# A change to a kernel

A Trainium2 kernel in raw Bass for eight cores. Each change is traced through the code before it is run; then its result is given, and at the end why.

## The inputs

From the reference program:

~~~python
kernel_name = 'mk_conv_preact_d2_conv_nhwc192_fe9032'
_drawn_inputs = setup_inputs
def setup_inputs(seed: int = 0):
    np.random.seed(seed)
    _w = jnp.asarray
    def _rec_inputs():
        import jax
        import jax.numpy as jnp
        _gk = jax.random.key(seed)
        x = -0.0003482 + 1 * jax.random.normal(jax.random.fold_in(_gk, 1), (4, 128, 192, 192), jnp.float32)
        return x
    x = _rec_inputs()
    def _L0_conv_setup():
        import jax, jax.numpy as jnp
        import numpy as np
        K_SIZE = 7
        key = jax.random.key(seed)
        k0, k1, k2, k3 = jax.random.split(key, 4)
        B, C, H, W = (4, 128, 192, 192)
        O, K = (128, K_SIZE)
        x = jax.random.normal(k0, (B, C, H, W), dtype=jnp.float32)
        offsets = jax.random.normal(k1, (B, K, H, W), dtype=jnp.float32) * 0.5
        tumor_center = jax.random.uniform(k2, (B, 2), dtype=jnp.float32) * H
        kernel_w = jax.random.normal(k3, (O * K, C), dtype=jnp.float32) / np.sqrt(C)
        kernel_b = jnp.zeros((O * K,), dtype=jnp.float32)
        return {'x': x, 'offsets': offsets, 'tumor_center': tumor_center, 'kernel_w': kernel_w, 'kernel_b': kernel_b}
    _L0_conv_all = _L0_conv_setup()
    _L0_conv_in = {k: v for k, v in _L0_conv_all.items() if k in ('offsets', 'tumor_center', 'kernel_w', 'kernel_b', )}
    del _L0_conv_all
    def _L1_conv_setup():
        import jax, jax.numpy as jnp
        import numpy as np
        K_SIZE = 7
        key = jax.random.key(seed)
        k0, k1, k2, k3 = jax.random.split(key, 4)
        B, C, H, W = (4, 128, 192, 192)
        O, K = (128, K_SIZE)
        x = jax.random.normal(k0, (B, C, H, W), dtype=jnp.float32)
        offsets = jax.random.normal(k1, (B, K, H, W), dtype=jnp.float32) * 0.5
        tumor_center = jax.random.uniform(k2, (B, 2), dtype=jnp.float32) * H
        kernel_w = jax.random.normal(k3, (O * K, C), dtype=jnp.float32) / np.sqrt(C)
        kernel_b = jnp.zeros((O * K,), dtype=jnp.float32)
        return {'x': x, 'offsets': offsets, 'tumor_center': tumor_center, 'kernel_w': kernel_w, 'kernel_b': kernel_b}
    _L1_conv_all = _L1_conv_setup()
    _L1_conv_in = {k: v for k, v in _L1_conv_all.items() if k in ('offsets', 'tumor_center', 'kernel_w', 'kernel_b', )}
    del _L1_conv_all
    return {
        "x": x,
        "L0_conv_offsets": _L0_conv_in["offsets"],
        "L0_conv_tumor_center": _L0_conv_in["tumor_center"],
        "L0_conv_kernel_w": _L0_conv_in["kernel_w"],
        "L0_conv_kernel_b": _L0_conv_in["kernel_b"],
        "L1_conv_offsets": _L1_conv_in["offsets"],
        "L1_conv_tumor_center": _L1_conv_in["tumor_center"],
        "L1_conv_kernel_w": _L1_conv_in["kernel_w"],
        "L1_conv_kernel_b": _L1_conv_in["kernel_b"],
    }
def setup_inputs(seed=0):
    import zlib
    import numpy as np
    out = dict(_drawn_inputs(seed))
    spreads = {'L0_conv_kernel_b': (0.0, 0.1), 'L1_conv_kernel_b': (0.0, 0.1)}
    factors = {}
    for name, (base, spread) in spreads.items():
        noise = np.random.default_rng([zlib.crc32(name.encode()), seed]).standard_normal(out[name].shape)
        drawn = base * np.exp(spread * noise) if base else spread * noise
        out[name] = jnp.asarray(drawn.astype(out[name].dtype))
    for name, factor in factors.items():
        out[name] = (out[name] * factor).astype(out[name].dtype)
    return out
~~~

## The kernel

This version passes the check below.

~~~python
from contextlib import ExitStack
import concourse.bass as bass
from concourse import mybir
F32 = mybir.dt.float32
F32R = mybir.dt.float32r
BF16 = mybir.dt.bfloat16
ALU = mybir.AluOpType
ACT = mybir.ActivationFunctionType
AX = mybir.AxisListType
CORES = 8
C = 128
TAPS = 7
ALL_GROUPS = 32
EPS = 1e-5
LAYERS = 2
ORDER = "00001001001100100111000011111111"
BATCHES = (((0, 1), ()), ((2,), ()), ((3,), ()), ((4,), (0, 1)), ((5, 6), ()),
           ((7,), (2, 3)), ((8, 9), (4,)), ((10, 11), (5, 6, 7)), ((12, 13, 14, 15), ()), ((), (8, 9, 10, 11)),
           ((), (12, 13, 14, 15)))
HI0_SLOTS = (-1, -1, 0, 0, 2, 3, 3, 4, 4, 6, 6, 9, 12, 14, 14, 16)
SQUARE0_SLOTS = (-1, -1, -1, 0, 1, 2, 3, 5, 7, 8, 10, 11, 12, 13, 15, 16)
SQUARE1_SLOTS = (1, 2, 3, 5, 6, 8, 9, 11, 17, 19, 19, 20, 23, 24, 24, 25)
HI1_ON_ACT = (14,)
HI1_AHEAD = 2
HI_RING = (6, 4)
LO_RING = 4
S_RING = 2
SPREAD = (0.5, 0.75)
ADD_BY_DMA = tuple(range(14))
DMA_ADD_BEHIND = 3
Y_RING = 4
W0_AFTER, W1_AFTER = 1, 2
WARM_UP = (14, 14)
W1_SLOT = 2
S_BANKS = 3
Z_BANKS = 2
UNITS = 2
STEPS = ("mean", "squared mean", "variance", "guarded variance", "inverse", "mean W 1", "kept inverse", "bias of s",
         "correction", "std", "beta")
WINDOW = 7
GAPS = 4
class Plan:
    def __init__(self, groups):
        self.jobs = [(int(layer), ORDER[:p].count(layer)) for p, layer in enumerate(ORDER)]
        assert sorted(self.jobs) == [(layer, g) for layer in range(LAYERS) for g in range(groups)]
        self.slot = {job: p for p, job in enumerate(self.jobs)}
        self.chain_of, self.column, self.chains, columns = {}, {}, [], 0
        for n, batch in enumerate(BATCHES):
            batch_jobs = [(layer, g) for layer in range(LAYERS) for g in batch[layer]]
            for job in batch_jobs:
                self.chain_of[job], self.column[job] = n, columns
                columns += 1
            first = min(self.slot[job] for job in batch_jobs)
            fed = max(max(HI0_SLOTS[g], SQUARE0_SLOTS[g]) if layer == 0 else SQUARE1_SLOTS[g]
                      for layer, g in batch_jobs)
            fed = max(fed, first - 1 - WINDOW)
            if n > 1:
                fed = max(fed, self.chains[-1][2][-1] // GAPS)
            start, gaps = GAPS * (fed + 1), GAPS * (first - fed - 1)
            assert n == 0 or fed < first - 1
            share = SPREAD[gaps > GAPS] * gaps / len(STEPS)
            self.chains.append((fed, first, [start + int(share * i) for i in range(len(STEPS))]))
        self.columns = columns
        self.act = {p: [] for p in range(-1, len(self.jobs))}
        for p, work in self.act.items():
            work += [("hi", 1, g) for g in HI1_ON_ACT if self.slot[1, g] == p + HI1_AHEAD]
            work += [("hi", 0, g) for g in range(groups) if HI0_SLOTS[g] == p]
            work += [("square", 0, g) for g in range(groups) if g > 0 and SQUARE0_SLOTS[g] == p]
            work += [("square", 1, g) for g in range(groups) if SQUARE1_SLOTS[g] == p]
        self.roots = {(p, i): [] for p in range(len(self.jobs)) for i in range(2)}
        for n, (_, first, gaps) in enumerate(self.chains):
            if n > 0:
                p = gaps[STEPS.index("guarded variance")] // GAPS
                self.roots[(p + 1, 0) if p + 1 < first else (p, 1)].append(n)
    def count(self, kind, layer, g):
        done = 0
        for p in sorted(self.act):
            for k, l, i in self.act[p]:
                done += k == kind
                if (k, l, i) == (kind, layer, g):
                    return done
        raise KeyError((kind, layer, g))
def build(nc, x, w0, b0, w1, b1, out):
    GROUPS, _, N = x.shape
    COUNT = C * N
    S_COLS = N // S_BANKS
    UNIT = N // UNITS
    Z_COLS = UNIT // Z_BANKS
    plan = Plan(GROUPS)
    jobs, slot, chains = plan.jobs, plan.slot, plan.chains
    assert UNITS == 2 and max(S_COLS, Z_COLS) <= 512 and S_COLS * S_BANKS == Z_COLS * Z_BANKS * UNITS == N
    ctx = ExitStack()
    with ctx:
        def sb(name, shape, dt=F32):
            return ctx.enter_context(nc.sbuf_tensor(name, shape, dt))
        def sem(name):
            return ctx.enter_context(nc.semaphore(name))
        x_sb = sb("x_sb", [C, GROUPS, N])
        x_hi = [sb(f"x_hi{l}", [C, HI_RING[l], N], F32R) for l in range(LAYERS)]
        x_lo = sb("x_lo", [C, LO_RING, N], F32R)
        s_sb = sb("s_sb", [C, S_RING, N])
        y_sb = sb("y_sb", [C, Y_RING, N])
        act_junk = sb("act_junk", [C, 2, N], BF16)
        dve_junk = sb("dve_junk", [C, N], BF16)
        x_sums = sb("x_sums", [C, 2, GROUPS])
        y_sum = sb("y_sum", [C, UNITS, GROUPS])
        x1_squares = sb("x1_squares", [C, GROUPS])
        mean = sb("mean", [C, plan.columns])
        squared_mean = sb("squared_mean", [C, plan.columns])
        mean_w = sb("mean_w", [C, plan.columns])
        var = sb("var", [C, plan.columns])
        squared_root = sb("squared_root", [C, plan.columns])
        root = sb("root", [C, plan.columns])
        inv_var = sb("inv_var", [C, plan.columns])
        s_bias = sb("s_bias", [C, plan.columns])
        beta = sb("beta", [C, plan.columns])
        w_in = sb("w_in", [C, LAYERS, TAPS * C])
        b_in = sb("b_in", [C, LAYERS, TAPS])
        w_sum = sb("w_sum", [C, LAYERS, C])
        w_row = sb("w_row", [C, LAYERS])
        b_sum = sb("b_sum", [C, LAYERS])
        wt1 = sb("wt1", [C, C])
        wt_hi = sb("wt_hi", [C, LAYERS, C], F32R)
        wt_lo = sb("wt_lo", [C, LAYERS, C], F32R)
        ones = sb("ones", [C, 512], F32R)
        averaging = sb("averaging", [C, C])
        ident = sb("ident", [C, C])
        s_ps = ctx.enter_context(nc.psum_tensor("s_ps", [C, S_BANKS, 512], F32))
        z_ps = ctx.enter_context(nc.psum_tensor("z_ps", [C, UNITS, Z_BANKS, 512], F32))
        stat_ps = ctx.enter_context(nc.psum_tensor("stat_ps", [C, 512], F32))
        turned = (z_ps[:, 0, 0, 0:C], s_ps[:, S_BANKS - 1, S_COLS:S_COLS + C])
        names = ("var", "inverse", "correction", "std")
        chain_ps = stat_ps[:, 64:64 + len(names) * 16].rearrange("p (i k) -> p i k", k=16)
        x_loaded = [sem(f"x_loaded{g}") for g in range(GROUPS)]
        w_loaded = [sem(f"w_loaded{l}") for l in range(LAYERS)]
        stored = sem("stored")
        ident_ready = sem("ident_ready")
        consts_ready = sem("consts_ready")
        w_summed = [sem(f"w_summed{l}") for l in range(LAYERS)]
        w_turned = sem("w_turned")
        w_hi_ready = sem("w_hi_ready")
        w_ready = sem("w_ready")
        hi_ready = sem("hi_ready")
        hi1_ready = sem("hi1_ready")
        first_lo_ready = sem("first_lo_ready")
        lo_ready = sem("lo_ready")
        squared = sem("squared")
        first_squared = sem("first_squared")
        sums_ready = sem("sums_ready")
        s_ready = sem("s_ready")
        prod_ready = sem("prod_ready")
        y_ready = sem("y_ready")
        added = sem("added")
        y_added = [sem(f"y_added{g}") for g in ADD_BY_DMA]
        stat_ready = sem("stat_ready")
        step_done = sem("step_done")
        root_ready = sem("root_ready")
        def wait(e, s, value):
            if value > 0:
                e.wait_ge(s, value)
        def wait_step(e, n, name):
            e.wait_ge(step_done, len(STEPS) * n + STEPS.index(name) + 1)
        def span(n, layer=None):
            first = sum(len(groups) for batch in BATCHES[:n] for groups in batch)
            k0, k1 = (len(groups) for groups in BATCHES[n])
            at, end = {None: (0, k0 + k1), 0: (0, k0), 1: (k0, k0 + k1)}[layer]
            return slice(first + at, first + end), slice(at, end)
        def hi_of(layer, g):
            return x_hi[layer][:, g % HI_RING[layer]]
        def wait_hi(e, layer, g):
            if layer == 1 and g not in HI1_ON_ACT:
                e.wait_ge(hi1_ready, g + 1 - sum(i < g for i in HI1_ON_ACT))
            else:
                e.wait_ge(hi_ready, plan.count("hi", layer, g))
        def wait_hi_free(e, layer, g):
            if g >= HI_RING[layer]:
                e.wait_ge(prod_ready, UNITS * (slot[layer, g - HI_RING[layer]] + 1))
        def by_dma(p):
            layer, g = jobs[p]
            return layer == 1 and g in ADD_BY_DMA
        def added_count(p, a):
            return sum(1 if a == 0 and q == p else UNITS for q in range(p + 1) if not by_dma(q))
        def wait_z_free(e, p, a):
            if p >= 0 and by_dma(p):
                e.wait_ge(y_ready, UNITS * p + a + 1)
            elif p >= 0:
                e.wait_ge(added, added_count(p, a))
        def unit_of(tile, a):
            return tile[:, UNIT * a:UNIT * (a + 1)].rearrange("p (k n) -> p k n", k=Z_BANKS)
        block = ctx.enter_context(nc.Block())
        @block.sync
        def _(sp):
            def load_w(l, w, b):
                sp.dma_start(w_in[:, l], w.rearrange("(o k) c -> o (k c)", k=TAPS)).then_inc(w_loaded[l], 16)
                sp.dma_start(b_in[:, l], b.rearrange("(o k) -> o k", k=TAPS)).then_inc(w_loaded[l], 16)
            for g in range(GROUPS):
                sp.dma_start(x_sb[:, g], x[g]).then_inc(x_loaded[g], 16)
                if g == W0_AFTER:
                    load_w(0, w0, b0)
                if g == W1_AFTER:
                    load_w(1, w1, b1)
            for g in range(GROUPS - 1):
                if g in ADD_BY_DMA:
                    sp.wait_ge(y_added[g], 16)
                else:
                    sp.wait_ge(added, added_count(slot[1, g], 1))
                sp.dma_start(out[g], x_sb[:, g]).then_inc(stored, 16)
            last = GROUPS - 1
            for a in range(UNITS):
                part = slice(UNIT * a, UNIT * (a + 1))
                sp.wait_ge(added, added_count(slot[1, last], a))
                sp.dma_start(out[last][:, part], x_sb[:, last, part]).then_inc(stored, 16)
            sp.wait_ge(stored, 16 * (GROUPS + UNITS - 1))
        @block.scalar
        def _(act):
            def weights_hi(l):
                nc.scalar.activation(wt_hi[:, l], turned[l], ACT.Copy).then_inc(w_hi_ready, 1)
            def split_hi(layer, g):
                wait_hi_free(act, layer, g)
                if layer == 0:
                    act.wait_ge(x_loaded[g], 16)
                    nc.scalar.activation(hi_of(0, g), x_sb[:, g], ACT.Copy,
                                         accum_out=x_sums[:, 0, g:g + 1]).then_inc(hi_ready, 1)
                else:
                    act.wait_ge(added, added_count(slot[0, g], 1))
                    nc.scalar.activation(hi_of(1, g), x_sb[:, g], ACT.Copy).then_inc(hi_ready, 1)
            def square(layer, g):
                n = plan.count("square", layer, g)
                if layer == 0:
                    act.wait_ge(x_loaded[g], 16)
                else:
                    act.wait_ge(added, added_count(slot[0, g], 1))
                wait(act, squared, n - 2)
                to = x_sums[:, 1, g:g + 1] if layer == 0 else x1_squares[:, g:g + 1]
                nc.scalar.activation(act_junk[:, n % 2], x_sb[:, g], ACT.Square,
                                     accum_out=to).then_inc(squared, 1)
            def take_root(n):
                of, _ = span(n)
                wait_step(act, n, "guarded variance")
                nc.scalar.activation(root[:, of], var[:, of], ACT.Sqrt).then_inc(root_ready, 1)
                act.wait_ge(root_ready, 2 * n + 1)
                nc.scalar.activation(squared_root[:, of], root[:, of], ACT.Square).then_inc(root_ready, 1)
            def scale_sums(p):
                layer, g = jobs[p]
                column = plan.column[layer, g]
                wait_step(act, plan.chain_of[layer, g], "bias of s")
                act.wait_ge(sums_ready, p + 1)
                wait(act, y_ready, UNITS * (p + 1 - S_RING))
                nc.scalar.activation(s_sb[:, p % S_RING].rearrange("p (k n) -> p k n", k=S_BANKS),
                                     s_ps[:, :, 0:S_COLS], ACT.Identity, scale=inv_var[:, column:column + 1],
                                     bias=s_bias[:, column:column + 1]).then_inc(s_ready, 1)
            nc.scalar.preload_act_table(ACT.Sqrt)
            for kind, layer, g in plan.act[-1]:
                if kind == "hi":
                    split_hi(layer, g)
                else:
                    square(layer, g)
            act.wait_ge(w_turned, 1)
            weights_hi(0)
            take_root(0)
            for p in range(len(jobs)):
                if p == W1_SLOT:
                    act.wait_ge(sums_ready, p + 1)
                    nc.scalar.activation(wt1[:], turned[1], ACT.Copy).then_inc(w_hi_ready, 1)
                    weights_hi(1)
                scale_sums(p)
                for n in plan.roots[p, 0]:
                    take_root(n)
                for kind, layer, g in plan.act[p]:
                    if kind == "hi":
                        split_hi(layer, g)
                    else:
                        square(layer, g)
                for n in plan.roots[p, 1]:
                    take_root(n)
        @block.gpsimd
        def _(pool):
            nc.gpsimd.memset(ident[:], 0.0).then_inc(ident_ready, 1)
            pool.wait_ge(ident_ready, 1)
            nc.gpsimd.affine_select(out=ident[:], in_=ident[:], compare_op=ALU.not_equal, fill=1.0, base=0,
                                    pattern=[[-1, C]], channel_multiplier=1).then_inc(ident_ready, 1)
            def add_by_dma(p):
                g = jobs[p][1]
                pool.wait_ge(y_ready, UNITS * (p + 1))
                nc.gpsimd.dma_start(x_sb[:, g], y_sb[:, g % Y_RING], accum_op=ALU.add).then_inc(y_added[g], 16)
            for p, (layer, g) in enumerate(jobs):
                if p >= DMA_ADD_BEHIND and by_dma(p - DMA_ADD_BEHIND):
                    add_by_dma(p - DMA_ADD_BEHIND)
                ahead = p + 1
                if ahead < len(jobs) and jobs[ahead][0] == 1 and jobs[ahead][1] not in HI1_ON_ACT:
                    nxt = jobs[ahead][1]
                    pool.wait_ge(added, added_count(slot[0, nxt], 1))
                    wait_hi_free(pool, 1, nxt)
                    nc.gpsimd.tensor_scalar(hi_of(1, nxt), x_sb[:, nxt], 1.0, 0.0, ALU.mult,
                                            ALU.add).then_inc(hi1_ready, 1)
                if p == W1_SLOT + 1:
                    pool.wait_ge(w_hi_ready, LAYERS + 1)
                    nc.gpsimd.tensor_tensor(wt_lo[:, 1], wt1[:], wt_hi[:, 1].bitcast(F32),
                                            ALU.subtract).then_inc(w_ready, 1)
                if p == 0:
                    continue
                wait_hi(pool, layer, g)
                wait(pool, prod_ready, UNITS * (p + 1 - LO_RING))
                nc.gpsimd.tensor_tensor(x_lo[:, p % LO_RING], x_sb[:, g], hi_of(layer, g).bitcast(F32),
                                        ALU.subtract).then_inc(lo_ready, 1)
            for p in range(len(jobs) - DMA_ADD_BEHIND, len(jobs)):
                if by_dma(p):
                    add_by_dma(p)
        @block.tensor
        def _(pe):
            def turn_weights(l):
                pe.wait_ge(w_summed[l], 1)
                nc.tensor.transpose(turned[l], w_sum[:, l], ident[:]).then_inc(w_turned, 1)
            def add_channels(n):
                wait(pe, step_done, len(STEPS) * n)
                k = sum(len(groups) for groups in BATCHES[n])
                (_, at0), (_, at1) = span(n, 0), span(n, 1)
                mean_and_sq = stat_ps[:, 0:2 * k].rearrange("p (j g) -> p j g", j=2)
                for layer, groups in enumerate(BATCHES[n]):
                    for g in groups:
                        if (layer, g) == (0, 0):
                            pe.wait_ge(first_squared, 1)
                        else:
                            pe.wait_ge(squared, plan.count("square", layer, g))
                    if groups and layer == 0:
                        of = slice(groups[0], groups[-1] + 1)
                        pe.wait_ge(hi_ready, plan.count("hi", 0, groups[-1]))
                        mm = nc.tensor.matmul(mean_and_sq[:, :, at0], averaging[:], x_sums[:, :, of], start=True,
                                              stop=True)
                    if groups and layer == 1:
                        of = slice(groups[0], groups[-1] + 1)
                        pe.wait_ge(y_ready, UNITS * (slot[0, groups[-1]] + 1))
                        sums = (x_sums[:, 0, of], y_sum[:, 0, of], y_sum[:, 1, of])
                        for i, part in enumerate(sums):
                            nc.tensor.matmul(mean_and_sq[:, 0, at1], averaging[:], part, start=i == 0,
                                             stop=i == len(sums) - 1)
                        mm = nc.tensor.matmul(mean_and_sq[:, 1, at1], averaging[:], x1_squares[:, of], start=True,
                                              stop=True)
                mm.then_inc(stat_ready, 1)
            def channel_sums(p):
                layer, g = jobs[p]
                if p == 0:
                    pe.wait_ge(first_lo_ready, 1)
                else:
                    pe.wait_ge(lo_ready, p)
                wait_hi(pe, layer, g)
                wait(pe, s_ready, p)
                if p == W1_SLOT:
                    turn_weights(1)
                for part, tile in enumerate((hi_of(layer, g), x_lo[:, p % LO_RING])):
                    for k in range(S_BANKS):
                        mm = nc.tensor.matmul(s_ps[:, k, 0:S_COLS], ones[:, 0:C], tile[:, S_COLS * k:S_COLS * (k + 1)],
                                              start=part == 0, stop=part == 1)
                mm.then_inc(sums_ready, 1)
            def products(p, a):
                layer, g = jobs[p]
                hi, lo = hi_of(layer, g), x_lo[:, p % LO_RING]
                pe.wait_ge(w_ready, layer + 1)
                wait_z_free(pe, p - 1, a)
                terms = ((wt_hi, hi), (wt_hi, lo), (wt_lo, hi))
                for n, (wt, tile) in enumerate(terms):
                    for k in range(Z_BANKS):
                        mm = nc.tensor.matmul(z_ps[:, a, k, 0:Z_COLS], wt[:, layer], unit_of(tile, a)[:, k],
                                              start=n == 0, stop=n == len(terms) - 1)
                mm.then_inc(prod_ready, 1)
            def warm_up(count):
                for _ in range(count):
                    nc.tensor.matmul(z_ps[:, 1, 1], ones[:, 0:C], ones[:], start=True, stop=True)
            pe.wait_ge(consts_ready, 2)
            warm_up(WARM_UP[0])
            channel_sums(0)
            pe.wait_ge(ident_ready, 2)
            turn_weights(0)
            add_channels(0)
            for n, chain in enumerate(chains):
                if n > 0 and chain[0] < 0:
                    add_channels(n)
            warm_up(WARM_UP[1])
            for p in range(len(jobs)):
                products(p, 0)
                if p + 1 < len(jobs):
                    channel_sums(p + 1)
                products(p, 1)
                for n, chain in enumerate(chains):
                    if n > 0 and chain[0] == p:
                        add_channels(n)
        @block.vector
        def _(dve):
            def sum_taps(l):
                dve.wait_ge(w_loaded[l], 32)
                nc.vector.tensor_reduce(w_sum[:, l], w_in[:, l].rearrange("p (k c) -> p c k", k=TAPS), AX.X,
                                        ALU.add).then_inc(w_summed[l], 1)
                nc.vector.tensor_reduce(b_sum[:, l:l + 1], b_in[:, l], AX.X, ALU.add).then_inc(w_summed[l], 1)
                dve.wait_ge(w_summed[l], 1)
                nc.vector.tensor_reduce(w_row[:, l:l + 1], w_sum[:, l], AX.X, ALU.add).then_inc(w_summed[l], 1)
            def weights_lo():
                dve.wait_ge(w_hi_ready, 1)
                nc.vector.tensor_tensor(wt_lo[:, 0], turned[0], wt_hi[:, 0].bitcast(F32),
                                        ALU.subtract).then_inc(w_ready, 1)
            def step(n, i):
                name = STEPS[i]
                of, at = span(n)
                k = at.stop
                mean_ps, mean_sq = stat_ps[:, 0:k], stat_ps[:, k:2 * k]
                ps = {key: chain_ps[:, j, 0:k] for j, key in enumerate(names)}
                if name == "mean":
                    dve.wait_ge(stat_ready, n + 1)
                    op = nc.vector.tensor_copy(mean[:, of], mean_ps)
                if name == "squared mean":
                    wait_step(dve, n, "mean")
                    op = nc.vector.tensor_tensor(squared_mean[:, of], mean_ps, mean[:, of], ALU.mult)
                if name == "variance":
                    wait_step(dve, n, "squared mean")
                    op = nc.vector.tensor_tensor(ps["var"], mean_sq, squared_mean[:, of], ALU.subtract)
                if name == "guarded variance":
                    wait_step(dve, n, "variance")
                    op = nc.vector.tensor_scalar(var[:, of], ps["var"], 0.0, EPS, ALU.max, ALU.add)
                if name == "inverse":
                    wait_step(dve, n, "guarded variance")
                    op = nc.vector.reciprocal(ps["inverse"], var[:, of])
                if name == "mean W 1":
                    for l in range(LAYERS):
                        if BATCHES[n][l]:
                            to, part = span(n, l)
                            dve.wait_ge(w_summed[l], 3)
                            op = nc.vector.tensor_scalar(mean_w[:, to], stat_ps[:, part], w_row[:, l:l + 1], None, ALU.mult)
                if name == "kept inverse":
                    wait_step(dve, n, "inverse")
                    op = nc.vector.tensor_copy(inv_var[:, of], ps["inverse"])
                if name == "bias of s":
                    wait_step(dve, n, "inverse")
                    op = nc.vector.scalar_tensor_tensor(out=s_bias[:, of], in0=ps["inverse"], scalar=-float(C),
                                                        in1=mean[:, of], op0=ALU.mult, op1=ALU.mult)
                if name == "correction":
                    wait_step(dve, n, "inverse")
                    dve.wait_ge(root_ready, 2 * (n + 1))
                    op = nc.vector.scalar_tensor_tensor(out=ps["correction"], in0=ps["inverse"], scalar=-0.5,
                                                        in1=squared_root[:, of], op0=ALU.mult, op1=ALU.mult)
                if name == "std":
                    wait_step(dve, n, "correction")
                    op = nc.vector.scalar_tensor_tensor(out=ps["std"], in0=ps["correction"], scalar=1.5,
                                                        in1=root[:, of], op0=ALU.add, op1=ALU.mult)
                if name == "beta":
                    wait_step(dve, n, "std")
                    for l in range(LAYERS):
                        if BATCHES[n][l]:
                            to, part = span(n, l)
                            op = nc.vector.scalar_tensor_tensor(
                                out=beta[:, to], in0=chain_ps[:, names.index("std"), part],
                                scalar=b_sum[:, l:l + 1], in1=mean_w[:, to], op0=ALU.mult, op1=ALU.subtract)
                op.then_inc(step_done, 1)
            def steps_due(gap):
                for n, (_, _, gaps) in enumerate(chains):
                    for i in range(len(STEPS)):
                        if n > 0 and gaps[i] == gap:
                            step(n, i)
            def multiply(p, a):
                layer, g = jobs[p]
                column = plan.column[layer, g]
                dve.wait_ge(s_ready, p + 1)
                dve.wait_ge(prod_ready, UNITS * p + a + 1)
                z = to = z_ps[:, a, :, 0:Z_COLS]
                if by_dma(p):
                    if g >= Y_RING:
                        dve.wait_ge(y_added[g - Y_RING], 16)
                    to = unit_of(y_sb[:, g % Y_RING], a)
                nc.vector.scalar_tensor_tensor(out=to, in0=z, scalar=beta[:, column:column + 1],
                                               in1=unit_of(s_sb[:, p % S_RING], a), op0=ALU.add, op1=ALU.mult,
                                               accum_out=None if layer else y_sum[:, a, g:g + 1]).then_inc(y_ready, 1)
            def add(p, a):
                layer, g = jobs[p]
                dve.wait_ge(y_ready, UNITS * p + a + 1)
                z, xs = z_ps[:, a, :, 0:Z_COLS], unit_of(x_sb[:, g], a)
                nc.vector.tensor_tensor(xs, z, xs, ALU.add).then_inc(added, 1)
            nc.vector.memset(ones[:].bitcast(F32), 1.0).then_inc(consts_ready, 1)
            nc.vector.memset(averaging[:], 1.0 / COUNT).then_inc(consts_ready, 1)
            dve.wait_ge(x_loaded[0], 16)
            nc.vector.scalar_tensor_tensor(out=dve_junk[:], in0=x_sb[:, 0], scalar=1.0, in1=x_sb[:, 0],
                                           op0=ALU.mult, op1=ALU.mult,
                                           accum_out=x_sums[:, 1, 0:1]).then_inc(first_squared, 1)
            wait_hi(dve, *jobs[0])
            nc.vector.tensor_tensor(x_lo[:, 0], x_sb[:, 0], hi_of(0, 0).bitcast(F32),
                                    ALU.subtract).then_inc(first_lo_ready, 1)
            sum_taps(0)
            for i in range(len(STEPS)):
                if STEPS[i] == "correction":
                    weights_lo()
                step(0, i)
            sum_taps(1)
            for p, (layer, g) in enumerate(jobs):
                wait_step(dve, plan.chain_of[layer, g], "beta")
                for a in range(UNITS):
                    multiply(p, a)
                    steps_due(GAPS * p + 2 * a)
                    if not by_dma(p):
                        add(p, a)
                    steps_due(GAPS * p + 2 * a + 1)
def kernel(x, L0_conv_offsets, L0_conv_tumor_center, L0_conv_kernel_w, L0_conv_kernel_b,
           L1_conv_offsets, L1_conv_tumor_center, L1_conv_kernel_w, L1_conv_kernel_b):
    import numpy as np
    import concourse.bacc as bacc
    from concourse.bass_utils import run_bass_kernel_spmd
    x = np.asarray(x)
    B, _, H, W = x.shape
    per_image = CORES // B
    groups, gw = ALL_GROUPS // per_image, W // ALL_GROUPS
    shared = {"w0": L0_conv_kernel_w, "b0": L0_conv_kernel_b, "w1": L1_conv_kernel_w, "b1": L1_conv_kernel_b}
    shared = {n: np.ascontiguousarray(a) for n, a in shared.items()}
    cut = x.reshape(B, C, H, per_image, groups, gw).transpose(0, 3, 4, 1, 2, 5)
    cut = np.ascontiguousarray(cut).reshape(CORES, groups, C, H * gw)
    nc = bacc.Bacc("TRN2", target_bir_lowering=False, num_devices=1, dynamic_dma_scratch_size=4096)
    arrays = {"x": cut[0], **shared}
    aps = [nc.dram_tensor(n, a.shape, mybir.dt.from_np(a.dtype), kind="ExternalInput").ap() for n, a in arrays.items()]
    out = nc.dram_tensor("out", cut[0].shape, mybir.dt.from_np(x.dtype), kind="ExternalOutput").ap()
    build(nc, *aps, out)
    run = run_bass_kernel_spmd(nc, [{"x": cut[i], **shared} for i in range(CORES)], core_ids=list(range(CORES)))
    joined = np.stack([run.results[i]["out"] for i in range(CORES)])
    joined = joined.reshape(B, per_image, groups, C, H, gw).transpose(0, 3, 4, 1, 2, 5)
    return np.ascontiguousarray(joined).reshape(B, C, H, W)
~~~

## The check

Each version is built for the chip and then run in the instruction-level simulator with its race detector on. The run must end, and the outputs must be finite and agree with the reference within bounds. A version can fail by a data race, a semaphore race, a deadlock, NaN or inf, wrong values, a read of memory that it has not written, or a refusal by the build. The simulator fills memory that was never written with NaN and refuses most reads of bytes that still belong to an earlier tile.

## Change 1, to the kernel above

~~~diff
--- before.py
+++ after.py
@@ -20,15 +20,15 @@
 HI0_SLOTS = (-1, -1, 0, 0, 2, 3, 3, 4, 4, 6, 6, 9, 12, 14, 14, 16)
 SQUARE0_SLOTS = (-1, -1, -1, 0, 1, 2, 3, 5, 7, 8, 10, 11, 12, 13, 15, 16)
 SQUARE1_SLOTS = (1, 2, 3, 5, 6, 8, 9, 11, 17, 19, 19, 20, 23, 24, 24, 25)
-HI1_ON_ACT = (14,)
+HI1_ON_ACT = ()
+UNSPLIT = (11, 13, 15)
+POOL_ADDS = (11, 13)
+Y_RING = 2
 HI1_AHEAD = 2
 HI_RING = (6, 4)
 LO_RING = 4
 S_RING = 2
 SPREAD = (0.5, 0.75)
-ADD_BY_DMA = tuple(range(14))
-DMA_ADD_BEHIND = 3
-Y_RING = 4
 W0_AFTER, W1_AFTER = 1, 2
 WARM_UP = (14, 14)
 W1_SLOT = 2
@@ -124,6 +124,7 @@
         wt_lo = sb("wt_lo", [C, LAYERS, C], F32R)
         ones = sb("ones", [C, 512], F32R)
         averaging = sb("averaging", [C, C])
+        whole_ones = sb("whole_ones", [C, C])
         ident = sb("ident", [C, C])
         s_ps = ctx.enter_context(nc.psum_tensor("s_ps", [C, S_BANKS, 512], F32))
         z_ps = ctx.enter_context(nc.psum_tensor("z_ps", [C, UNITS, Z_BANKS, 512], F32))
@@ -151,7 +152,7 @@
         prod_ready = sem("prod_ready")
         y_ready = sem("y_ready")
         added = sem("added")
-        y_added = [sem(f"y_added{g}") for g in ADD_BY_DMA]
+        pool_added = sem("pool_added")
         stat_ready = sem("stat_ready")
         step_done = sem("step_done")
         root_ready = sem("root_ready")
@@ -169,19 +170,24 @@
             return x_hi[layer][:, g % HI_RING[layer]]
         def wait_hi(e, layer, g):
             if layer == 1 and g not in HI1_ON_ACT:
-                e.wait_ge(hi1_ready, g + 1 - sum(i < g for i in HI1_ON_ACT))
+                e.wait_ge(hi1_ready, g + 1 - sum(i < g for i in UNSPLIT))
             else:
                 e.wait_ge(hi_ready, plan.count("hi", layer, g))
         def wait_hi_free(e, layer, g):
             if g >= HI_RING[layer]:
                 e.wait_ge(prod_ready, UNITS * (slot[layer, g - HI_RING[layer]] + 1))
-        def by_dma(p):
+        def unsplit(p):
             layer, g = jobs[p]
-            return layer == 1 and g in ADD_BY_DMA
+            return layer == 1 and g in UNSPLIT
+        def on_pool(p):
+            layer, g = jobs[p]
+            return layer == 1 and g in POOL_ADDS
         def added_count(p, a):
-            return sum(1 if a == 0 and q == p else UNITS for q in range(p + 1) if not by_dma(q))
+            return sum(1 if a == 0 and q == p else UNITS for q in range(p + 1) if not on_pool(q))
+        def lo_count(p):
+            return sum(not unsplit(q) for q in range(1, p + 1))
         def wait_z_free(e, p, a):
-            if p >= 0 and by_dma(p):
+            if p >= 0 and on_pool(p):
                 e.wait_ge(y_ready, UNITS * p + a + 1)
             elif p >= 0:
                 e.wait_ge(added, added_count(p, a))
@@ -200,8 +206,8 @@
                 if g == W1_AFTER:
                     load_w(1, w1, b1)
             for g in range(GROUPS - 1):
-                if g in ADD_BY_DMA:
-                    sp.wait_ge(y_added[g], 16)
+                if g in POOL_ADDS:
+                    sp.wait_ge(pool_added, UNITS * (POOL_ADDS.index(g) + 1))
                 else:
                     sp.wait_ge(added, added_count(slot[1, g], 1))
                 sp.dma_start(out[g], x_sb[:, g]).then_inc(stored, 16)
@@ -279,15 +285,16 @@
             pool.wait_ge(ident_ready, 1)
             nc.gpsimd.affine_select(out=ident[:], in_=ident[:], compare_op=ALU.not_equal, fill=1.0, base=0,
                                     pattern=[[-1, C]], channel_multiplier=1).then_inc(ident_ready, 1)
-            def add_by_dma(p):
+            def add_on_pool(p):
                 g = jobs[p][1]
-                pool.wait_ge(y_ready, UNITS * (p + 1))
-                nc.gpsimd.dma_start(x_sb[:, g], y_sb[:, g % Y_RING], accum_op=ALU.add).then_inc(y_added[g], 16)
+                for a in range(UNITS):
+                    pool.wait_ge(y_ready, UNITS * p + a + 1)
+                    part = slice(UNIT * a, UNIT * (a + 1))
+                    nc.gpsimd.tensor_tensor(x_sb[:, g, part], x_sb[:, g, part], y_sb[:, POOL_ADDS.index(g) % Y_RING, part],
+                                            ALU.add).then_inc(pool_added, 1)
             for p, (layer, g) in enumerate(jobs):
-                if p >= DMA_ADD_BEHIND and by_dma(p - DMA_ADD_BEHIND):
-                    add_by_dma(p - DMA_ADD_BEHIND)
                 ahead = p + 1
-                if ahead < len(jobs) and jobs[ahead][0] == 1 and jobs[ahead][1] not in HI1_ON_ACT:
+                if ahead < len(jobs) and jobs[ahead][0] == 1 and not unsplit(ahead):
                     nxt = jobs[ahead][1]
                     pool.wait_ge(added, added_count(slot[0, nxt], 1))
                     wait_hi_free(pool, 1, nxt)
@@ -297,15 +304,14 @@
                     pool.wait_ge(w_hi_ready, LAYERS + 1)
                     nc.gpsimd.tensor_tensor(wt_lo[:, 1], wt1[:], wt_hi[:, 1].bitcast(F32),
                                             ALU.subtract).then_inc(w_ready, 1)
-                if p == 0:
+                if p > 1 and on_pool(p - 2):
+                    add_on_pool(p - 2)
+                if p == 0 or unsplit(p):
                     continue
                 wait_hi(pool, layer, g)
                 wait(pool, prod_ready, UNITS * (p + 1 - LO_RING))
                 nc.gpsimd.tensor_tensor(x_lo[:, p % LO_RING], x_sb[:, g], hi_of(layer, g).bitcast(F32),
                                         ALU.subtract).then_inc(lo_ready, 1)
-            for p in range(len(jobs) - DMA_ADD_BEHIND, len(jobs)):
-                if by_dma(p):
-                    add_by_dma(p)
         @block.tensor
         def _(pe):
             def turn_weights(l):
@@ -339,10 +345,18 @@
                 mm.then_inc(stat_ready, 1)
             def channel_sums(p):
                 layer, g = jobs[p]
+                if unsplit(p):
+                    pe.wait_ge(added, added_count(slot[0, g], 1))
+                    wait(pe, s_ready, p)
+                    for k in range(S_BANKS):
+                        mm = nc.tensor.matmul(s_ps[:, k, 0:S_COLS], whole_ones[:], x_sb[:, g, S_COLS * k:S_COLS * (k + 1)],
+                                              start=True, stop=True)
+                    mm.then_inc(sums_ready, 1)
+                    return
                 if p == 0:
                     pe.wait_ge(first_lo_ready, 1)
                 else:
-                    pe.wait_ge(lo_ready, p)
+                    pe.wait_ge(lo_ready, lo_count(p))
                 wait_hi(pe, layer, g)
                 wait(pe, s_ready, p)
                 if p == W1_SLOT:
@@ -357,6 +371,12 @@
                 hi, lo = hi_of(layer, g), x_lo[:, p % LO_RING]
                 pe.wait_ge(w_ready, layer + 1)
                 wait_z_free(pe, p - 1, a)
+                if unsplit(p):
+                    for k in range(Z_BANKS):
+                        mm = nc.tensor.matmul(z_ps[:, a, k, 0:Z_COLS], wt1[:], unit_of(x_sb[:, g], a)[:, k], start=True,
+                                              stop=True)
+                    mm.then_inc(prod_ready, 1)
+                    return
                 terms = ((wt_hi, hi), (wt_hi, lo), (wt_lo, hi))
                 for n, (wt, tile) in enumerate(terms):
                     for k in range(Z_BANKS):
@@ -366,7 +386,7 @@
             def warm_up(count):
                 for _ in range(count):
                     nc.tensor.matmul(z_ps[:, 1, 1], ones[:, 0:C], ones[:], start=True, stop=True)
-            pe.wait_ge(consts_ready, 2)
+            pe.wait_ge(consts_ready, 3)
             warm_up(WARM_UP[0])
             channel_sums(0)
             pe.wait_ge(ident_ready, 2)
@@ -460,10 +480,8 @@
                 dve.wait_ge(s_ready, p + 1)
                 dve.wait_ge(prod_ready, UNITS * p + a + 1)
                 z = to = z_ps[:, a, :, 0:Z_COLS]
-                if by_dma(p):
-                    if g >= Y_RING:
-                        dve.wait_ge(y_added[g - Y_RING], 16)
-                    to = unit_of(y_sb[:, g % Y_RING], a)
+                if on_pool(p):
+                    to = unit_of(y_sb[:, POOL_ADDS.index(g) % Y_RING], a)
                 nc.vector.scalar_tensor_tensor(out=to, in0=z, scalar=beta[:, column:column + 1],
                                                in1=unit_of(s_sb[:, p % S_RING], a), op0=ALU.add, op1=ALU.mult,
                                                accum_out=None if layer else y_sum[:, a, g:g + 1]).then_inc(y_ready, 1)
@@ -474,6 +492,7 @@
                 nc.vector.tensor_tensor(xs, z, xs, ALU.add).then_inc(added, 1)
             nc.vector.memset(ones[:].bitcast(F32), 1.0).then_inc(consts_ready, 1)
             nc.vector.memset(averaging[:], 1.0 / COUNT).then_inc(consts_ready, 1)
+            nc.vector.memset(whole_ones[:], 1.0).then_inc(consts_ready, 1)
             dve.wait_ge(x_loaded[0], 16)
             nc.vector.scalar_tensor_tensor(out=dve_junk[:], in0=x_sb[:, 0], scalar=1.0, in1=x_sb[:, 0],
                                            op0=ALU.mult, op1=ALU.mult,
@@ -492,7 +511,7 @@
                 for a in range(UNITS):
                     multiply(p, a)
                     steps_due(GAPS * p + 2 * a)
-                    if not by_dma(p):
+                    if not on_pool(p):
                         add(p, a)
                     steps_due(GAPS * p + 2 * a + 1)
 def kernel(x, L0_conv_offsets, L0_conv_tumor_center, L0_conv_kernel_w, L0_conv_kernel_b,
~~~

### Trace

1. The diff, hunk by hunk.
- Constants: `HI1_ON_ACT` becomes empty; `UNSPLIT = (11, 13, 15)`, `POOL_ADDS = (11, 13)` and `Y_RING = 2` appear; the DMA-add constants go.
- Buffers: `whole_ones` [128, 128] F32 is added and `y_sb` halves.
- Semaphores: `pool_added` replaces 14 `y_added`.
- Helpers: `wait_hi`, `added_count`, `lo_count`, `unsplit`, `on_pool` and `wait_z_free` are changed or new.
- Sync: the wait in front of each store of `out[g]`.
- Pool: the accumulating DMA becomes two `tensor_tensor` adds, two slots late; splits are skipped for unsplit jobs.
- PE: unsplit jobs use F32 matmuls straight from `x_sb`; `consts_ready` is now 3.
- DVE: `multiply` targets `y_sb` only for two jobs, `add` runs for the rest, and one memset is new.

2. Slots. `ORDER` puts layer 1 at p = 4, 7, 10, 13, 14, 17, 18, 19 and 24..31 (g = 8..15). So g11 is p27, g13 is p29 and g15 is p31. `on_pool` holds at 27 and 29, `unsplit` at 27, 29 and 31. N = 192*6 = 1152, S_COLS = 384, UNIT = 576, Z_COLS = 288.

3. Leftover names. Every former use of `by_dma`, `ADD_BY_DMA`, `DMA_ADD_BEHIND` and `y_added` lies in a changed hunk: sync store, `added_count`, `wait_z_free`, Pool, `multiply`, main loop. `HI1_AHEAD` stays for the plan, where it loops over nothing. `Y_RING` is defined once. No name dangles.

4. Does `hi1_ready` still count right? Pool increments it for g0..g10 (11), g12 (12) and g14 (13). `g + 1 - sum(i < g for i in UNSPLIT)` gives 11 for g10, 13-1 = 12 for g12 and 15-2 = 13 for g14. With `HI1_ON_ACT` empty, layer 1 never reaches `plan.count("hi", 1, ...)`, which would raise `KeyError`. `hi_ready` now counts layer 0 only, the same list that ACT executes. The counts agree.

5. Does `lo_ready` match? Pool increments at p1..p26 (26), p28 (27) and p30 (28). `lo_count(26)` = 26, `lo_count(28)` = 28-1 = 27, `lo_count(30)` = 30-2 = 28. At p1, `lo_count` = 1. For the ring, p28 writes slot 0 after `prod_ready` 50, so p24 is done; p30 writes slot 2 after 54, so p26 is done. Slots 3 and 1 are untouched by p27, p29 and p31. The hi ring: g12 takes slot 0 after `prod_ready` 2*(24+1) = 50, and g14 takes slot 2 after 54, the previous readers being p24 and p26. Pool's own lo subtraction of those jobs also came earlier, because PE waited on its `lo_ready` before the matmuls.

6. `added`. DVE alone increments it, twice per job except 27 and 29. `added_count(slot[0,11], 1)`, slot 16, is 34; slot 22 (g14 layer 0) gives 46; slot 26 gives 54. p28 gives 56, p30 gives 60 and p31 gives 61 then 62. Increments happen when `not on_pool(p)`, the predicate of the count. `added_count` at an `on_pool` p would not cover that job's `multiply`, yet `wait_z_free` routes that case to `y_ready`, so it never occurs.

7. z banks. For products(27,0) PE waits for `added` 53; for products(28,0), `y_ready` 55, i.e. multiply(27,0), the last reader of that unit since `to` is in `y_sb`. products(29,0) waits `added` 55, products(30,0) `y_ready` 59. Elsewhere `multiply` writes z in place and `add` reads it back after `y_ready`, with PE held by `added`. Each unit has its own two banks, so no PE write meets a DVE access in one bank, the collision the Trainium skill's PSUM page warns of.

8. Unsplit `channel_sums(27)`: waits `added` 34 and `s_ready` 27, then `whole_ones[:]` times `x_sb[:, g, 384k:384k+384]`, start and stop on one matmul per bank. Who wrote `whole_ones`? The third DVE memset; PE waited for `consts_ready` 3 before anything. Both operands are F32, as with `averaging` and `x_sums`, so no F32R rounding is expected of `x_sb`. Is 384 ≤ 512? Yes. `turn_weights(1)` is skipped by the early return only if p2 were unsplit; it is (0, 2), so it runs.

9. Unsplit `products`: stationary `wt1[:]`, moving `unit_of(x_sb[:, g], a)[:, k]`, 288 columns. Is `wt1` visible to PE, which waits only on `w_ready` 2? The two increments are DVE's `weights_lo` and Pool's `wt_lo[:, 1]`, and Pool first waits `w_hi_ready` 3, which includes ACT's copy into `wt1`. The value 2 needs both. Values: `wt1` copies `turned[1]`, the same orientation as `wt_hi[:, 1]`; hi+lo of it approximated this product, so F32 gives the same quantity.

10. Write after read on `x_sb`, now read by PE directly. At p31, add(31,0) writes unit 0 behind multiply(31,0), which waits `s_ready` 32 (channel sums of the whole tile done, through `sums_ready` and ACT) and `prod_ready` 63. products(31,1) may still run but reads columns 576..1151, while the add writes 0..575. Could the two overlap? The slices are disjoint. Pool at p27 and p29 writes each half after `y_ready` 2p+a+1, which follows the same two waits. The ACT square of these groups precedes the stats chain, whose "beta" DVE awaits before multiply. For the layer-1 adds that moved from DMA to DVE, `multiply` sits behind PE, which waited for both Pool splits, so Pool's reads are over.

11. Read after write on the same tile: Pool's add(27) reads `x_sb` written by DVE add(0,11); PE waited `added` 34, then `prod_ready`, then `y_ready`. `y_sb` has slot 0 for g11 and slot 1 for g13, each written once, so no reuse wait is required. The two Pool halves touch disjoint bytes. Each core stays on its own partitions, and neither operand is PSUM.

12. Deadlock around the tail. Pool p27: g12 hi needs `prod_ready` 50, then skip. p28: lo after 50. p29: g14 hi needs 54, then add(27) needs `y_ready` 55 and 56. PE's products(27,1) follows channel_sums(28), needing `lo_ready` 27 and `hi1_ready` 12, already given. So 56 arrives with Pool at p29. p30: lo gives 28, which channel_sums(30) needs after products(29,0); products(29,0) needs `added` 55 from DVE only. p31: add(29) needs `y_ready` 60, and channel_sums(31) needs no Pool. `add_on_pool` runs before the `unsplit` continue, so it is not lost. Nothing circles.

13. Stores. Sync waits `pool_added` 2 for g11 and 4 for g13; Pool posts 2, then 4. The g12 store waits `added` 56, g14 waits 60, and the last tile waits 61 and 62. All totals are reached. The removed `y_added` semaphores had no other consumers than these stores and `multiply`.

14. Space: `y_sb` loses 9216 bytes per partition, `whole_ones` adds 512. It shrinks.

15. Weighing. No count, order or operand came out wrong. The riskiest access is the in-place update of `x_sb` while PE reads that tile raw; `dve.wait_ge(s_ready, p + 1)` with `dve.wait_ge(prod_ready, UNITS * p + a + 1)` closes it. The forecast is a pass, with small residue for a rule on F32 matmuls not seen here.

Verdict before the run: it passes the check (chance of passing: 91 in 100).

### Result

The version passed the check. It also gave the right result on a Trainium2 chip.

## Why change 1 passed

A near version deadlocked:

~~~text
DeadlockException: Deadlock detected!
simulate(): machine quiescent with 7 timeline(s) still parked — deadlock:
  Core 0: DVE waits for PE, PE waits for PL, PL waits for DVE.
  Core 0: DVE is stuck at I-2027 (TensorScalarPtr, kernel.py:485): prod_ready (Sem134) is 55 and must be >= 56. PE I-1370 (Matmult, kernel.py:376) would add 1, but comes 9 instructions after I-1360, where PE is stuck; 8 more instructions would add to it.
  Core 0: PE is stuck at I-1360 (EventSemaphore, just before kernel.py:366): lo_ready (Sem129) is 26 and must be >= 27. PL I-540 (TensorTensor, kernel.py:313) would add 1, but comes 2 instructions after I-537, where PL is stuck; 1 more instruction would add to it.
[cut]
~~~

From that version to this one:

~~~diff
--- before.py
+++ after.py
@@ -305,6 +305,6 @@
                     nc.gpsimd.tensor_tensor(wt_lo[:, 1], wt1[:], wt_hi[:, 1].bitcast(F32),
                                             ALU.subtract).then_inc(w_ready, 1)
-                if p > 0 and on_pool(p - 1):
-                    add_on_pool(p - 1)
+                if p > 1 and on_pool(p - 2):
+                    add_on_pool(p - 2)
                 if p == 0 or unsplit(p):
                     continue
~~~

The easiest place to break is where Pool issues its add for job 27. `add_on_pool(27)` waits for `y_ready` 55 and then 56. The second count comes from `multiply(27, 1)`, which needs `prod_ready` 56. PE's program order is `products(27, 0)`, `channel_sums(28)`, `products(27, 1)`, and `channel_sums(28)` needs `lo_ready` 27, posted by Pool's subtraction for job 28.

The line `if p > 1 and on_pool(p - 2)` puts the add in Pool's iteration 29, after that subtraction. Job 29 has the same shape: its add is in iteration 31, after the subtraction for job 30 brings `lo_ready` to 28.

The near version's `on_pool(p - 1)` put the add in iteration 28, before the subtraction. Its message shows exactly this ring: DVE has `prod_ready` 55 and needs 56, PE has `lo_ready` 26 and needs 27, and the Pool instruction that would add it comes 2 after the one where Pool is stuck. The cut text does not name Pool's semaphore; it is likely `y_ready` at 56.

The rule comes from the code: each engine runs its own stream in order, so a wait must not stand before the instruction that its producer needs.

The trace in hindsight. The forecast was right, and step 12 decided it by tracing Pool iterations 27 to 31 against PE.
Step 2 is false: "layer 1 is at p = 4, 7, 10, 13, 14": the fourth is 11, since `ORDER` has 1 at 10 and 11. The slots used later are unaffected.
Step 6 is false: "p30 gives 60 and p31 gives 61 then 62". With jobs 27 and 29 left out, p30 gives 29 * 2 = 58 and p31 gives 59, then 60.
Step 13 repeats it: "g14 waits 60, and the last tile waits 61 and 62"; the values are 58, 59 and 60. DVE posts 60 in all, so a wait for 62 would hang, and "All totals are reached" did not follow from the trace's numbers.
The pass settles the F32 matmul doubt in step 15.

To carry over. When work with a wait moves onto an in-order engine that also feeds another engine's next job, place it by tracing one full ring: which instruction posts the awaited count, and whether that needs something this engine issues only afterwards.
